# A change to a kernel

A Trainium2 kernel in Tile for eight cores. Each change is traced through the code before it is run; then its result is given, and at the end why.

## The inputs

From the reference program:

~~~python
kernel_name = 'mk_xattn_seq_d1_seqx_r4_64a91f'
~~~

The reference program's inputs, by name, type and shape, before any split over the cores:

~~~text
x: bfloat16 [16, 112, 320]
ctx_2048: bfloat16 [16, 375, 512]
fside_S_0: bfloat16 [112]
L0_xattn_W_q: bfloat16 [320, 320]
L0_xattn_W_k: bfloat16 [512, 320]
L0_xattn_W_v: bfloat16 [512, 320]
L0_xattn_W_k_ip: bfloat16 [512, 320]
L0_xattn_W_v_ip: bfloat16 [512, 320]
L0_xattn_W_out: bfloat16 [320, 320]
L0_xattn_b_out: bfloat16 [320]
~~~

## The kernel

This version passes the check below.

~~~python
from contextlib import ExitStack
from concourse import mybir
from concourse.libnrt import (
    PhysicalAddress,
    get_dma_mask_from_physical,
    logical_to_physical_core_id,
)
F32 = mybir.dt.float32
BF = mybir.dt.bfloat16
ACT = mybir.ActivationFunctionType
ALU = mybir.AluOpType
AX = mybir.AxisListType
ET = mybir.EngineType
S, C, E, H, DH, T, NIP = 112, 320, 512, 20, 16, 371, 4
TB = 124
NT = (124, 124, 123)
VW_ = 21
CH = 4
CW = CH * S
CS = (128, 128, 64)
LSC = 2.0 ** 20
GROUPS = [list(range(8))]
def input_shard_spec():
    b8 = ("core_a", "core_b", "hbm")
    return {"x": (b8, None, None), "ctx_2048": (b8, None, None)}
def kernel(tc, ins, outs):
    nc = tc.nc
    x, ctx, fside = ins["x"], ins["ctx_2048"], ins["fside_S_0"]
    W = {k: ins["L0_xattn_" + k] for k in ("W_q", "W_k", "W_v", "W_k_ip", "W_v_ip", "W_out", "b_out")}
    out = outs[0]
    PE, V, A, G, SP = nc.tensor, nc.vector, nc.scalar, nc.gpsimd, nc.sync
    with ExitStack() as st:
        sb = st.enter_context(tc.sbuf_pool(name="sb", bufs=1))
        ps_s = st.enter_context(tc.psum_pool(name="ps_s", bufs=3))
        ps_y = st.enter_context(tc.psum_pool(name="ps_y", bufs=2))
        ps_m = st.enter_context(tc.psum_pool(name="ps_m", bufs=2))
        ps_r = st.enter_context(tc.psum_pool(name="ps_r", bufs=1))
        def t(shape, dt, name):
            return sb.tile(shape, dt, name=name)
        def bank(kind, shape, dt=F32):
            return {"s": ps_s, "y": ps_y, "m": ps_m, "r": ps_r}[kind].tile(shape, dt, name=kind)
        cx = [t([TB, 3, E], BF, f"cx{b}") for b in range(2)]
        ip_sb = t([8, E], BF, "ip_sb")
        wk = t([128, 4, C], BF, "wk")
        wv = t([128, 4, C + 8], BF, "wv")
        wki = t([128, 4, C], BF, "wki")
        wvi = t([128, 4, C], BF, "wvi")
        wq = t([80, 4, C], BF, "wq")
        wo = t([128, 3, C], BF, "wo")
        x_sb = t([S, 2, C], BF, "x_sb")
        bb = t([1, C], BF, "bb")
        fs_b = t([S, 1], BF, "fs_b")
        fs = t([S, 1], F32, "fs")
        wz = t([128, 512], BF, "wz")
        ident = t([128, 128], BF, "ident")
        m8 = t([128, 8], F32, "m8")
        ones = t([128, 1], BF, "ones")
        onr = t([1, S], BF, "onr")
        NPT = 3
        PT = [t([TB, 3, CW + 16], BF, f"PT{i}") for i in range(NPT)]
        PR = [t([TB, 3, CW + 16], BF, f"PR{i}") for i in range(NPT)]
        kT = [t([128, 3, 3 * TB], BF, f"kT{b}") for b in range(2)]
        qb = [t([128, 3, 8, S], BF, f"qb{b}") for b in range(2)]
        va = [t([TB, 3, H, VW_], BF, f"va{b}") for b in range(2)]
        gat = [t([S, 7, C], BF, f"gat{b}") for b in range(2)]
        cT = [t([128, 4, 3 * TB], BF, f"cT{b}") for b in range(2)]
        U = [[t([TB, 3 * TB], BF, f"U{b}{i}") for i in range(3)] for b in range(2)]
        xT = t([80, 4, 2 * S], BF, "xT")
        qT = t([128, 3, 2 * S], BF, "qT")
        ipn = t([8, E], BF, "ipn")
        sq = t([8, E], F32, "sq")
        n2 = t([8, 1], F32, "n2")
        ipT = t([128, 4, 8], BF, "ipT")
        bdk = t([128, 3, 2, 8, 4], BF, "bdk")
        bdv = t([128, 3, 2, 8, 4], BF, "bdv")
        aip = t([S, 2, 80], F32, "aip")
        VWt = [t([80, C], BF, f"VW{b}") for b in range(2)]
        osb = [t([S, C], BF, f"osb{b}") for b in range(2)]
        oview = out.rearrange("(r b) s c -> b s r c", b=2)
        def w512(w):
            return w[:, :].rearrange("(k p) c -> p k c", p=128)
        R = {}
        def setup():
            cv = ctx[0, 0:372, :].rearrange("(p j) e -> p j e", j=3)
            SP.dma_start(out=cx[0][:, 0:2, :], in_=cv[:, 0:2, :])
            A.dma_start(out=x_sb[:, 0, :], in_=x[0, :, :])
            SP.dma_start(out=cx[0][:, 2, :], in_=cv[:, 2, :])
            A.dma_start(out=wq[:], in_=W["W_q"][:, :].rearrange("(k p) c -> p k c", p=80))
            A.preload_act_table_set("natural_log_exp_and_others")
            SP.dma_start(out=wk[:], in_=w512(W["W_k"]))
            SP.dma_start(out=wv[:, :, 0:C], in_=w512(W["W_v"]))
            SP.dma_start(out=cx[1][:], in_=ctx[1, 0:372, :].rearrange("(p j) e -> p j e", j=3))
            SP.dma_start(out=x_sb[:, 1, :], in_=x[1, :, :])
            SP.dma_start(out=wki[:], in_=w512(W["W_k_ip"]))
            SP.dma_start(out=wvi[:], in_=w512(W["W_v_ip"]))
            SP.dma_start(out=wo[:, 0:2, :], in_=W["W_out"][0:256, :].rearrange("(k p) c -> p k c", p=128))
            SP.dma_start(out=wo[0:64, 2, :], in_=W["W_out"][256:320, :])
            V.memset(wz[:], 0.0)
            pz = bank("y", [128, 512])
            for _ in range(6):
                PE.matmul(pz[:], lhsT=wz[:, 0:128], rhs=wz[:], start=True, stop=True)
            G.memset(ident[:], 1.0)
            G.affine_select(out=ident[:], in_=ident[:], pattern=[[-1, 128]], compare_op=ALU.is_equal,
                            fill=0.0, base=0, channel_multiplier=1)
            G.memset(m8[:], DH ** -0.5)
            G.affine_select(out=m8[:], in_=m8[:], pattern=[[-16, 8]], compare_op=ALU.is_ge,
                            fill=0.0, base=0, channel_multiplier=1)
            G.affine_select(out=m8[:], in_=m8[:], pattern=[[16, 8]], compare_op=ALU.is_ge,
                            fill=0.0, base=15, channel_multiplier=-1)
            for b in range(2):
                G.dma_start(out=ip_sb[4 * b:4 * b + 4, :], in_=ctx[b, 371:375, :])
            G.memset(ones[:], 1.0)
            G.memset(onr[:], 1.0)
            for i in range(NPT):
                G.memset(PT[i][:, :, CW:CW + 16], 0.0)
                G.memset(PR[i][:, :, CW:CW + 16], 0.0)
            for b in range(2):
                G.memset(va[b][:, :, :, 16:17], 1.0)
                G.memset(kT[b][64:128, 2, :], 0.0)
                G.memset(qb[b][64:128, 2, :, :], 0.0)
            G.dma_start(out=fs_b[:], in_=fside[:].unsqueeze(1))
            G.dma_start(out=bb[:], in_=W["b_out"][:].unsqueeze(0))
        def ctrans(b, kinds=("s", "s"), js=(0, 1, 2), pc=None):
            if pc is None:
                pc = [bank(kinds[i], [128, 2, 3 * TB], BF) for i in range(2)]
            for j in js:
                for k in range(4):
                    PE.transpose(pc[k // 2][:, k % 2, j * TB:(j + 1) * TB], cx[b][:, j, 128 * k:128 * (k + 1)], ident[0:TB, 0:TB])
            return pc
        def cevac(b, pc):
            V.tensor_copy(out=cT[b][:, 0:2, :], in_=pc[0][:])
            if b == 0:
                A.copy(out=cT[b][:, 2:4, :], in_=pc[1][:])
            else:
                V.tensor_copy(out=cT[b][:, 2:4, :], in_=pc[1][:])
        def xtrans(b, kind="m"):
            bs = slice(b * S, (b + 1) * S)
            px = bank(kind, [80, 4, S], BF)
            for k in range(4):
                PE.transpose(px[:, k, :], x_sb[:, b, 80 * k:80 * k + 80], ident[0:S, 0:S])
            V.tensor_copy(out=xT[:, :, bs], in_=px[:])
        def qproj(b, kind="m"):
            bs = slice(b * S, (b + 1) * S)
            pq = bank(kind, [128, 3, S])
            for i in range(3):
                for k in range(4):
                    PE.matmul(pq[0:CS[i], i, :], lhsT=wq[:, k, 128 * i:128 * i + CS[i]], rhs=xT[:, k, bs],
                              start=k == 0, stop=k == 3)
            return pq
        def qblk(b, i, pq):
            bs = slice(b * S, (b + 1) * S)
            n = CS[i]
            nh = n // 16
            eng, src = (V, pq[0:n, i, :]) if b == 0 else (G, qT[0:n, i, bs])
            eng.tensor_tensor(out=qb[b][0:n, i, 0:nh, :], in0=src.unsqueeze(1).broadcast_to([n, nh, S]),
                              in1=m8[0:n, 0:nh].unsqueeze(2).broadcast_to([n, nh, S]), op=ALU.mult)
        def qcopy(b, pq):
            bs = slice(b * S, (b + 1) * S)
            A.copy(out=qT[:, 0:2, bs], in_=pq[:, 0:2, :])
            A.copy(out=qT[0:64, 2, bs], in_=pq[0:64, 2, :])
        def kproj(b, i, kind="m"):
            pk = bank(kind, [128, 3 * TB])
            for k in range(4):
                PE.matmul(pk[0:CS[i]], lhsT=wk[:, k, 128 * i:128 * i + CS[i]], rhs=cT[b][:, k, :], start=k == 0, stop=k == 3)
            A.copy(out=kT[b][0:CS[i], i, :], in_=pk[0:CS[i]])
        def gram(b, i, kind="m"):
            pg = bank(kind, [TB, 3 * TB])
            for k in range(4):
                PE.matmul(pg[:, i * TB:], lhsT=cT[b][:, k, i * TB:(i + 1) * TB], rhs=cT[b][:, k, i * TB:], start=k == 0, stop=k == 3)
            V.tensor_copy(out=U[b][i][:, i * TB:(i + 1) * TB], in_=pg[:, i * TB:(i + 1) * TB])
            if i < 2:
                A.mul(out=U[b][i][:, (i + 1) * TB:], in_=pg[:, (i + 1) * TB:], mul=2.0)
        def vproj(b, j, kind="m"):
            pv = bank(kind, [TB, C + 8])
            for k in range(4):
                PE.matmul(pv[:], lhsT=cT[b][:, k, j * TB:(j + 1) * TB], rhs=wv[:, k, :], start=k == 0, stop=k == 3)
            A.copy(out=va[b][:, j, :, 0:16], in_=pv[:, 0:C].rearrange("p (h d) -> p h d", d=16))
            V.tensor_copy(out=va[b][:, j, :, 17:21], in_=pv[:, C + 4 * b:C + 4 * b + 4].unsqueeze(1).broadcast_to([TB, H, 4]))
        def ip_norm():
            V.tensor_tensor(out=sq[:], in0=ip_sb[:], in1=ip_sb[:], op=ALU.mult)
            V.tensor_reduce(out=n2[:], in_=sq[:], axis=AX.X, op=ALU.add)
            V.tensor_scalar(out=n2[:], in0=n2[:], scalar1=1e-24, scalar2=None, op0=ALU.max)
            A.activation(out=n2[:], in_=n2[:], func=ACT.Ln, scale=LSC)
            A.activation(out=n2[:], in_=n2[:], func=ACT.Exp, scale=-0.5)
            V.tensor_scalar(out=ipn[:], in0=ip_sb[:], scalar1=n2[:], scalar2=0.5 * LSC, op0=ALU.mult, op1=ALU.mult)
        def ip_trans(kind="m"):
            pt = bank(kind, [128, 8, 8], BF)
            for k in range(4):
                PE.transpose(pt[:, k, :], ip_sb[:, 128 * k:128 * (k + 1)], ident[0:8, 0:8])
                PE.transpose(pt[:, 4 + k, :], ipn[:, 128 * k:128 * (k + 1)], ident[0:8, 0:8])
            V.tensor_copy(out=wv[:, :, C:C + 8], in_=pt[:, 4:8, :])
            V.tensor_copy(out=ipT[:], in_=pt[:, 0:4, :])
        def ip_kv(wt, bd, kind="m"):
            pk = bank(kind, [128, 3, 2, 4])
            for i in range(3):
                for k in range(4):
                    PE.matmul(pk[0:CS[i], i], lhsT=wt[:, k, 128 * i:128 * i + CS[i]], rhs=ipT[:, k, :], start=k == 0, stop=k == 3)
            for i in range(3):
                n, nh = CS[i], CS[i] // 16
                for b in range(2):
                    V.tensor_tensor(out=bd[0:n, i, b, 0:nh, :], in0=pk[0:n, i, b, :].unsqueeze(1).broadcast_to([n, nh, 4]),
                                    in1=m8[0:n, 0:nh].unsqueeze(2).broadcast_to([n, nh, 4]), op=ALU.mult)
        def ip_score(b, kind="m"):
            pa = bank(kind, [S, 80])
            for i in range(3):
                n, nh = CS[i], CS[i] // 16
                PE.matmul(pa[:, 32 * i:32 * i + 4 * nh], lhsT=qT[0:n, i, b * S:(b + 1) * S], rhs=bdk[0:n, i, b, 0:nh, :], start=True, stop=True)
            V.tensor_copy(out=aip[:, b, :], in_=pa[:])
        def ip_vw(b, kind="m"):
            pw = bank(kind, [80, C])
            for i in range(3):
                n, nh = CS[i], CS[i] // 16
                PE.matmul(pw[32 * i:32 * i + 4 * nh, :], lhsT=bdv[0:n, i, b, 0:nh, :], rhs=wo[0:n, i, :], start=True, stop=True)
            A.mul(out=VWt[b][:], in_=pw[:], mul=DH ** 0.5)
        def scores(b, c, nb):
            i, half = c // 2, c % 2
            for j in range(3):
                s_ = bank("s", [128, 512])
                PE.matmul(s_[0:NT[j], 0:CW], lhsT=kT[b][:, i, j * TB:j * TB + NT[j]],
                          rhs=qb[b][:, i, 4 * half:4 * half + 4, :], start=True, stop=True)
                A.activation(out=PT[nb][0:NT[j], j, 0:CW], in_=s_[0:NT[j], 0:CW], func=ACT.Exp)
        def ymul(b, nb, j):
            P_, Q_ = PT[nb], PR[nb]
            y_ = bank("y", [128, 512])
            for i2 in range(j + 1):
                PE.matmul(y_[0:NT[j], 0:CW], lhsT=U[b][i2][0:NT[i2], j * TB:j * TB + NT[j]],
                          rhs=P_[0:NT[i2], i2, 0:CW], start=i2 == 0, stop=i2 == j)
            V.tensor_tensor(out=Q_[0:NT[j], j, 0:CW], in0=y_[0:NT[j], 0:CW], in1=P_[0:NT[j], j, 0:CW], op=ALU.mult)
        def pv_(b, c, nb):
            for hh in range(CH):
                h = CH * c + hh
                for j in range(3):
                    PE.matmul(R[b][:, h * VW_:(h + 1) * VW_], lhsT=PT[nb][0:NT[j], j, hh * S:hh * S + 128],
                              rhs=va[b][0:NT[j], j, h, :], start=j == 0, stop=j == 2)
        def presum(nb):
            Q_ = PR[nb]
            G.tensor_tensor(out=Q_[:, 0, 0:CW], in0=Q_[:, 0, 0:CW], in1=Q_[:, 1, 0:CW], op=ALU.add)
            G.tensor_tensor(out=Q_[0:NT[2], 0, 0:CW], in0=Q_[0:NT[2], 0, 0:CW], in1=Q_[0:NT[2], 2, 0:CW], op=ALU.add)
        def nsq(b, c, nb, js):
            for hh in range(CH):
                h = CH * c + hh
                for j in js:
                    PE.matmul(R[b][:, 420 + h:421 + h], lhsT=PR[nb][0:NT[j], j, hh * S:hh * S + 128],
                              rhs=ones[0:NT[j], :], start=j == 0, stop=j == js[-1])
        tl = [dict() for _ in range(2)]
        def tail_a(b):
            d, r = tl[b], R[b]
            rv = r[0:S, 0:420].rearrange("p (h w) -> p h w", w=VW_)
            rz = d["rz"] = t([S, H], F32, f"rz{b}")
            V.reciprocal(out=rz[:], in_=rv[:, :, 16])
            at = d["at"] = t([S, H, DH], BF, f"at{b}")
            V.tensor_tensor(out=at[:], in0=rv[:, :, 0:16], in1=rz[:].unsqueeze(2).broadcast_to([S, H, DH]), op=ALU.mult)
            rz2 = d["rz2"] = t([S, H], F32, f"rz2{b}")
            V.tensor_tensor(out=rz2[:], in0=rz[:], in1=rz[:], op=ALU.mult)
            gs = d["gs"] = t([S, H, 4], F32, f"gs{b}")
            V.tensor_tensor(out=gs[:], in0=rv[:, :, 17:21], in1=rz[:].unsqueeze(2).broadcast_to([S, H, 4]), op=ALU.mult)
        def tail_b(b):
            d, r = tl[b], R[b]
            w_ = d["w"] = t([S, H], F32, f"w{b}")
            V.tensor_tensor(out=w_[:], in0=r[0:S, 420:440], in1=d["rz2"][:], op=ALU.mult)
            V.tensor_scalar(out=w_[:], in0=w_[:], scalar1=1e-24, scalar2=None, op0=ALU.max)
            A.activation(out=w_[:], in_=w_[:], func=ACT.Ln, scale=LSC)
            A.activation(out=w_[:], in_=w_[:], func=ACT.Exp, scale=-0.5)
        def tail_at(b, kind="m"):
            d = tl[b]
            aT = d["aT"] = t([128, 3, S], BF, f"aT{b}")
            pa = bank(kind, [128, 3, S], BF)
            for i in range(3):
                PE.transpose(pa[0:CS[i], i, :], d["at"][:, 8 * i:8 * i + CS[i] // 16, :], ident[0:S, 0:S])
            A.copy(out=aT[:, 0:2, :], in_=pa[:, 0:2, :])
            A.copy(out=aT[0:64, 2, :], in_=pa[0:64, 2, :])
        def tail_c(b):
            d = tl[b]
            fu = d["fu"] = t([S, H, 4], F32, f"fu{b}")
            V.tensor_tensor(out=fu[:], in0=d["gs"][:], in1=d["w"][:].unsqueeze(2).broadcast_to([S, H, 4]), op=ALU.mult)
            V.tensor_tensor(out=fu[:], in0=fu[:], in1=aip[:, b, :].rearrange("p (h n) -> p h n", n=4), op=ALU.add)
            mx = d["mx"] = t([S, H], F32, f"mx{b}")
            V.tensor_reduce(out=mx[:], in_=fu[:], axis=AX.X, op=ALU.max)
            V.tensor_tensor(out=fu[:], in0=fu[:], in1=mx[:].unsqueeze(2).broadcast_to([S, H, 4]), op=ALU.subtract)
            A.activation(out=fu[:], in_=fu[:], func=ACT.Exp)
        def tail_d(b):
            d = tl[b]
            fu = d["fu"]
            sm = d["sm"] = t([S, H], F32, f"sm{b}")
            V.tensor_reduce(out=sm[:], in_=fu[:], axis=AX.X, op=ALU.add)
            V.reciprocal(out=sm[:], in_=sm[:])
            pb = d["pb"] = t([S, H, 4], BF, f"pb{b}")
            V.scalar_tensor_tensor(out=pb[:], in0=fu[:], scalar=fs[:], in1=sm[:].unsqueeze(2).broadcast_to([S, H, 4]),
                                   op0=ALU.mult, op1=ALU.mult)
        def tail_o(b, kind="m"):
            d = tl[b]
            po = d["po"] = bank(kind, [S, C])
            PE.matmul(po[:], lhsT=ident[0:S, 0:S], rhs=x_sb[:, b, :], start=True, stop=False)
            PE.matmul(po[:], lhsT=onr[:], rhs=bb[:], start=False, stop=False)
            for i in range(3):
                PE.matmul(po[:], lhsT=d["aT"][0:CS[i], i, :], rhs=wo[0:CS[i], i, :], start=False, stop=False)
        def tail_e(b, kind="m"):
            d = tl[b]
            po = d["po"]
            pp = bank(kind, [80, S], BF)
            PE.transpose(pp[:], d["pb"][:], ident[0:S, 0:S])
            pbT = t([80, S], BF, f"pbT{b}")
            V.tensor_copy(out=pbT[:], in_=pp[:])
            PE.matmul(po[:], lhsT=pbT[:], rhs=VWt[b][:], start=False, stop=True)
            V.tensor_copy(out=osb[b][:, 0:160], in_=po[:, 0:160])
            A.copy(out=osb[b][:, 160:320], in_=po[:, 160:320])
        def send(b):
            recv = cc.sems[b]
            for arm in tc.SwitchCoreId([ET.Pool]):
                base = arm.logical - arm.logical % 8
                rank = arm.logical % 8
                phys = [logical_to_physical_core_id(base + r, arm.node_id_4, trn_type="TRN2") for r in range(8)]
                assert phys[rank] == arm.pa.phys
                if rank == 0:
                    cc.wait_entry_barrier(synchronizes=[gat[b][:]])
                    n = sum(bin(get_dma_mask_from_physical(phys[r], phys[0])).count("1") for r in range(1, 8))
                    cc.wait_inc(recv, n, acquire=[gat[b][:]])
                else:
                    pa = PhysicalAddress.from_phys(phys[0], node_id=arm.node_id_4)
                    cc.remote_dma(gat[b][:, rank - 1, :], osb[b][:], remote_sem=recv, pid=pa.pnc, routing_id=pa.rid,
                                  dma_engine_mask=get_dma_mask_from_physical(phys[rank], phys[0]))
            SP.dma_start(out=oview[b][:, 0, :], in_=osb[b][:])
            SP.dma_start(out=oview[b][:, 1:8, :], in_=gat[b][:])
        with tc.manual_schedule(engines={ET.PE, ET.DVE, ET.Activation, ET.Pool, ET.SP}):
            setup()
            pc = ctrans(0, js=(0, 1))
            ctrans(0, js=(2,), pc=pc)
            cevac(0, pc)
            xtrans(0, "m")
            pq0 = qproj(0, "m")
            qblk(0, 0, pq0)
            gram(0, 0, "y")
            gram(0, 1, "y")
            kproj(0, 0, "r")
            scores(0, 0, 0)
            qblk(0, 1, pq0)
            gram(0, 2, "y")
            kproj(0, 1, "m")
            ip_norm()
            qblk(0, 2, pq0)
            qcopy(0, pq0)
            kproj(0, 2, "m")
            ip_trans("y")
            vproj(0, 0, "m")
            vproj(0, 1, "m")
            vproj(0, 2, "m")
            G.memset(gat[0][:], 0.0)
            G.memset(gat[1][:], 0.0)
            cc = st.enter_context(tc.collective(replica_groups=GROUPS, shared_outs=[g[:] for g in gat], sems=2))
            G.tensor_copy(out=fs[:], in_=fs_b[:])
            held = {}
            def f_ct1():
                held["pc"] = ctrans(1, ("m", "m"))
                cevac(1, held["pc"])
            def f_q1():
                xtrans(1)
                pq = qproj(1)
                qcopy(1, pq)
                for i in range(3):
                    qblk(1, i, None)
            fill = {
                0: [f_ct1, f_q1],
                1: [lambda: kproj(1, 0), lambda: kproj(1, 1), lambda: kproj(1, 2)],
                2: [lambda: gram(1, 0), lambda: gram(1, 1), lambda: gram(1, 2)],
                3: [lambda: vproj(1, 0), lambda: vproj(1, 1), lambda: vproj(1, 2)],
                4: [lambda: ip_kv(wki, bdk), lambda: ip_kv(wvi, bdv), lambda: ip_score(0)],
                5: [lambda: ip_vw(0), lambda: ip_score(1), lambda: ip_vw(1)],
            }
            seq = [(b, c) for b in range(2) for c in range(5)]
            for n, (b, c) in enumerate(seq):
                nb = n % NPT
                f = list(fill.get(n, []))
                def filler():
                    if f:
                        f.pop(0)()
                if c == 0:
                    R[b] = bank("r", [128, 512])
                if n + 1 < len(seq):
                    scores(*seq[n + 1], (n + 1) % NPT)
                ymul(b, nb, 0)
                filler()
                ymul(b, nb, 1)
                pv_(b, c, nb)
                filler()
                if n == 9:
                    tail_a(1)
                ymul(b, nb, 2)
                if c > 0:
                    nsq(b, c - 1, (n - 1) % NPT, (0,))
                if c < 4:
                    presum(nb)
                filler()
                while f:
                    filler()
                if n == 5:
                    tail_at(0)
                    tail_c(0)
                    tail_d(0)
                if n == 6:
                    tail_o(0)
                    tail_e(0)
                    send(0)
                if c == 4:
                    if b == 0:
                        tail_a(0)
                    else:
                        tail_at(1)
                        tail_o(1)
                    nsq(b, c, nb, (0, 1, 2))
                    tail_b(b)
            tail_c(1)
            tail_d(1)
            tail_e(1)
            send(1)
~~~

## The check

Each version is built for the chip and then run in the instruction-level simulator with its race detector on. The run must end, and the outputs must be finite and agree with the reference within bounds. A version can fail by a data race, a semaphore race, a deadlock, NaN or inf, wrong values, a read of memory that it has not written, or a refusal by the build. The simulator fills memory that was never written with NaN and refuses most reads of bytes that still belong to an earlier tile. Tile gives a tile its slot at its first write; tiles of one tag take their slots in the order in which the code first writes them, while other ready work may be reordered; a deadlock over slots is found when the kernel is built.

## Change 1, to the kernel above

~~~diff
--- before.py
+++ after.py
@@ -80,59 +80,58 @@
         def w512(w):
             return w[:, :].rearrange("(k p) c -> p k c", p=128)
         R = {}
+        held = {}
         def setup():
-            cv = ctx[0, 0:372, :].rearrange("(p j) e -> p j e", j=3)
-            SP.dma_start(out=cx[0][:, 0:2, :], in_=cv[:, 0:2, :])
+            cv = [ctx[b, 0:372, :].rearrange("(p j) e -> p j e", j=3) for b in range(2)]
+            SP.dma_start(out=cx[0][:, 0, :], in_=cv[0][:, 0, :])
             A.dma_start(out=x_sb[:, 0, :], in_=x[0, :, :])
-            SP.dma_start(out=cx[0][:, 2, :], in_=cv[:, 2, :])
-            A.dma_start(out=wq[:], in_=W["W_q"][:, :].rearrange("(k p) c -> p k c", p=80))
+            SP.dma_start(out=cx[0][:, 1, :], in_=cv[0][:, 1, :])
+            A.dma_start(out=cx[0][:, 2, :], in_=cv[0][:, 2, :])
+            SP.dma_start(out=wq[:], in_=W["W_q"][:, :].rearrange("(k p) c -> p k c", p=80))
+            SP.dma_start(out=wk[:], in_=w512(W["W_k"]))
             A.preload_act_table_set("natural_log_exp_and_others")
-            SP.dma_start(out=wk[:], in_=w512(W["W_k"]))
+            SP.dma_start(out=x_sb[:, 1, :], in_=x[1, :, :])
             SP.dma_start(out=wv[:, :, 0:C], in_=w512(W["W_v"]))
-            SP.dma_start(out=cx[1][:], in_=ctx[1, 0:372, :].rearrange("(p j) e -> p j e", j=3))
-            SP.dma_start(out=x_sb[:, 1, :], in_=x[1, :, :])
+            SP.dma_start(out=cx[1][:], in_=cv[1])
             SP.dma_start(out=wki[:], in_=w512(W["W_k_ip"]))
             SP.dma_start(out=wvi[:], in_=w512(W["W_v_ip"]))
             SP.dma_start(out=wo[:, 0:2, :], in_=W["W_out"][0:256, :].rearrange("(k p) c -> p k c", p=128))
             SP.dma_start(out=wo[0:64, 2, :], in_=W["W_out"][256:320, :])
             V.memset(wz[:], 0.0)
             pz = bank("y", [128, 512])
-            for _ in range(6):
+            for _ in range(4):
                 PE.matmul(pz[:], lhsT=wz[:, 0:128], rhs=wz[:], start=True, stop=True)
             G.memset(ident[:], 1.0)
             G.affine_select(out=ident[:], in_=ident[:], pattern=[[-1, 128]], compare_op=ALU.is_equal,
                             fill=0.0, base=0, channel_multiplier=1)
+            for b in range(2):
+                G.dma_start(out=ip_sb[4 * b:4 * b + 4, :], in_=ctx[b, 371:375, :])
             G.memset(m8[:], DH ** -0.5)
             G.affine_select(out=m8[:], in_=m8[:], pattern=[[-16, 8]], compare_op=ALU.is_ge,
                             fill=0.0, base=0, channel_multiplier=1)
             G.affine_select(out=m8[:], in_=m8[:], pattern=[[16, 8]], compare_op=ALU.is_ge,
                             fill=0.0, base=15, channel_multiplier=-1)
-            for b in range(2):
-                G.dma_start(out=ip_sb[4 * b:4 * b + 4, :], in_=ctx[b, 371:375, :])
-            G.memset(ones[:], 1.0)
-            G.memset(onr[:], 1.0)
+            G.dma_start(out=fs_b[:], in_=fside[:].unsqueeze(1))
+            G.dma_start(out=bb[:], in_=W["b_out"][:].unsqueeze(0))
             for i in range(NPT):
                 G.memset(PT[i][:, :, CW:CW + 16], 0.0)
                 G.memset(PR[i][:, :, CW:CW + 16], 0.0)
             for b in range(2):
                 G.memset(va[b][:, :, :, 16:17], 1.0)
                 G.memset(kT[b][64:128, 2, :], 0.0)
-                G.memset(qb[b][64:128, 2, :, :], 0.0)
-            G.dma_start(out=fs_b[:], in_=fside[:].unsqueeze(1))
-            G.dma_start(out=bb[:], in_=W["b_out"][:].unsqueeze(0))
-        def ctrans(b, kinds=("s", "s"), js=(0, 1, 2), pc=None):
-            if pc is None:
-                pc = [bank(kinds[i], [128, 2, 3 * TB], BF) for i in range(2)]
+                G.memset(qb[b][64:128, 2, :, :].bitcast(F32), 0.0)
+            G.memset(ones[:], 1.0)
+            G.memset(onr[:], 1.0)
+            G.memset(gat[0][:].bitcast(F32), 0.0)
+            G.memset(gat[1][:].bitcast(F32), 0.0)
+            held["cc"] = st.enter_context(tc.collective(replica_groups=GROUPS, shared_outs=[g[:] for g in gat], sems=2))
+            G.tensor_copy(out=fs[:], in_=fs_b[:])
+        def ctr_half(b, pc, half, js=(0, 1, 2)):
             for j in js:
-                for k in range(4):
-                    PE.transpose(pc[k // 2][:, k % 2, j * TB:(j + 1) * TB], cx[b][:, j, 128 * k:128 * (k + 1)], ident[0:TB, 0:TB])
-            return pc
-        def cevac(b, pc):
-            V.tensor_copy(out=cT[b][:, 0:2, :], in_=pc[0][:])
-            if b == 0:
-                A.copy(out=cT[b][:, 2:4, :], in_=pc[1][:])
-            else:
-                V.tensor_copy(out=cT[b][:, 2:4, :], in_=pc[1][:])
+                for k in (2 * half, 2 * half + 1):
+                    PE.transpose(pc[half][:, k % 2, j * TB:(j + 1) * TB], cx[b][:, j, 128 * k:128 * (k + 1)], ident[0:TB, 0:TB])
+        def cev(b, pc, half, eng):
+            (V.tensor_copy if eng is V else A.copy)(out=cT[b][:, 2 * half:2 * half + 2, :], in_=pc[half][:])
         def xtrans(b, kind="m"):
             bs = slice(b * S, (b + 1) * S)
             px = bank(kind, [80, 4, S], BF)
@@ -146,18 +145,14 @@
                 for k in range(4):
                     PE.matmul(pq[0:CS[i], i, :], lhsT=wq[:, k, 128 * i:128 * i + CS[i]], rhs=xT[:, k, bs],
                               start=k == 0, stop=k == 3)
-            return pq
-        def qblk(b, i, pq):
+            A.copy(out=qT[:, 0:2, bs], in_=pq[:, 0:2, :])
+            A.copy(out=qT[0:64, 2, bs], in_=pq[0:64, 2, :])
+        def qblk(b, i, eng, h0=0, h1=8):
             bs = slice(b * S, (b + 1) * S)
             n = CS[i]
-            nh = n // 16
-            eng, src = (V, pq[0:n, i, :]) if b == 0 else (G, qT[0:n, i, bs])
-            eng.tensor_tensor(out=qb[b][0:n, i, 0:nh, :], in0=src.unsqueeze(1).broadcast_to([n, nh, S]),
-                              in1=m8[0:n, 0:nh].unsqueeze(2).broadcast_to([n, nh, S]), op=ALU.mult)
-        def qcopy(b, pq):
-            bs = slice(b * S, (b + 1) * S)
-            A.copy(out=qT[:, 0:2, bs], in_=pq[:, 0:2, :])
-            A.copy(out=qT[0:64, 2, bs], in_=pq[0:64, 2, :])
+            h1 = min(h1, n // 16)
+            eng.tensor_tensor(out=qb[b][0:n, i, h0:h1, :], in0=qT[0:n, i, bs].unsqueeze(1).broadcast_to([n, h1 - h0, S]),
+                              in1=m8[0:n, h0:h1].unsqueeze(2).broadcast_to([n, h1 - h0, S]), op=ALU.mult)
         def kproj(b, i, kind="m"):
             pk = bank(kind, [128, 3 * TB])
             for k in range(4):
@@ -212,13 +207,12 @@
                 n, nh = CS[i], CS[i] // 16
                 PE.matmul(pw[32 * i:32 * i + 4 * nh, :], lhsT=bdv[0:n, i, b, 0:nh, :], rhs=wo[0:n, i, :], start=True, stop=True)
             A.mul(out=VWt[b][:], in_=pw[:], mul=DH ** 0.5)
-        def scores(b, c, nb):
+        def score(b, c, nb, j):
             i, half = c // 2, c % 2
-            for j in range(3):
-                s_ = bank("s", [128, 512])
-                PE.matmul(s_[0:NT[j], 0:CW], lhsT=kT[b][:, i, j * TB:j * TB + NT[j]],
-                          rhs=qb[b][:, i, 4 * half:4 * half + 4, :], start=True, stop=True)
-                A.activation(out=PT[nb][0:NT[j], j, 0:CW], in_=s_[0:NT[j], 0:CW], func=ACT.Exp)
+            s_ = bank("s", [128, 512])
+            PE.matmul(s_[0:NT[j], 0:CW], lhsT=kT[b][:, i, j * TB:j * TB + NT[j]],
+                      rhs=qb[b][:, i, 4 * half:4 * half + 4, :], start=True, stop=True)
+            A.activation(out=PT[nb][0:NT[j], j, 0:CW], in_=s_[0:NT[j], 0:CW], func=ACT.Exp)
         def ymul(b, nb, j):
             P_, Q_ = PT[nb], PR[nb]
             y_ = bank("y", [128, 512])
@@ -243,22 +237,24 @@
                     PE.matmul(R[b][:, 420 + h:421 + h], lhsT=PR[nb][0:NT[j], j, hh * S:hh * S + 128],
                               rhs=ones[0:NT[j], :], start=j == 0, stop=j == js[-1])
         tl = [dict() for _ in range(2)]
+        def rview(b):
+            return R[b][0:S, 0:420].rearrange("p (h w) -> p h w", w=VW_)
+        def tail_z(b):
+            d, rv = tl[b], rview(b)
+            ez = d["ez"] = t([S, H], F32, f"ez{b}")
+            zc = d["zc"] = t([S, H], F32, f"zc{b}")
+            V.tensor_copy(out=zc[:], in_=rv[:, :, 16])
+            V.scalar_tensor_tensor(out=ez[:], in0=zc[:], scalar=1e-24, in1=zc[:], op0=ALU.mult, op1=ALU.mult)
         def tail_a(b):
-            d, r = tl[b], R[b]
-            rv = r[0:S, 0:420].rearrange("p (h w) -> p h w", w=VW_)
+            d, rv = tl[b], rview(b)
             rz = d["rz"] = t([S, H], F32, f"rz{b}")
-            V.reciprocal(out=rz[:], in_=rv[:, :, 16])
+            V.reciprocal(out=rz[:], in_=d["zc"][:])
             at = d["at"] = t([S, H, DH], BF, f"at{b}")
             V.tensor_tensor(out=at[:], in0=rv[:, :, 0:16], in1=rz[:].unsqueeze(2).broadcast_to([S, H, DH]), op=ALU.mult)
-            rz2 = d["rz2"] = t([S, H], F32, f"rz2{b}")
-            V.tensor_tensor(out=rz2[:], in0=rz[:], in1=rz[:], op=ALU.mult)
-            gs = d["gs"] = t([S, H, 4], F32, f"gs{b}")
-            V.tensor_tensor(out=gs[:], in0=rv[:, :, 17:21], in1=rz[:].unsqueeze(2).broadcast_to([S, H, 4]), op=ALU.mult)
         def tail_b(b):
             d, r = tl[b], R[b]
             w_ = d["w"] = t([S, H], F32, f"w{b}")
-            V.tensor_tensor(out=w_[:], in0=r[0:S, 420:440], in1=d["rz2"][:], op=ALU.mult)
-            V.tensor_scalar(out=w_[:], in0=w_[:], scalar1=1e-24, scalar2=None, op0=ALU.max)
+            V.tensor_tensor(out=w_[:], in0=r[0:S, 420:440], in1=d["ez"][:], op=ALU.max)
             A.activation(out=w_[:], in_=w_[:], func=ACT.Ln, scale=LSC)
             A.activation(out=w_[:], in_=w_[:], func=ACT.Exp, scale=-0.5)
         def tail_at(b, kind="m"):
@@ -272,7 +268,7 @@
         def tail_c(b):
             d = tl[b]
             fu = d["fu"] = t([S, H, 4], F32, f"fu{b}")
-            V.tensor_tensor(out=fu[:], in0=d["gs"][:], in1=d["w"][:].unsqueeze(2).broadcast_to([S, H, 4]), op=ALU.mult)
+            V.tensor_tensor(out=fu[:], in0=rview(b)[:, :, 17:21], in1=d["w"][:].unsqueeze(2).broadcast_to([S, H, 4]), op=ALU.mult)
             V.tensor_tensor(out=fu[:], in0=fu[:], in1=aip[:, b, :].rearrange("p (h n) -> p h n", n=4), op=ALU.add)
             mx = d["mx"] = t([S, H], F32, f"mx{b}")
             V.tensor_reduce(out=mx[:], in_=fu[:], axis=AX.X, op=ALU.max)
@@ -283,10 +279,9 @@
             fu = d["fu"]
             sm = d["sm"] = t([S, H], F32, f"sm{b}")
             V.tensor_reduce(out=sm[:], in_=fu[:], axis=AX.X, op=ALU.add)
-            V.reciprocal(out=sm[:], in_=sm[:])
             pb = d["pb"] = t([S, H, 4], BF, f"pb{b}")
             V.scalar_tensor_tensor(out=pb[:], in0=fu[:], scalar=fs[:], in1=sm[:].unsqueeze(2).broadcast_to([S, H, 4]),
-                                   op0=ALU.mult, op1=ALU.mult)
+                                   op0=ALU.mult, op1=ALU.divide)
         def tail_o(b, kind="m"):
             d = tl[b]
             po = d["po"] = bank(kind, [S, C])
@@ -302,9 +297,9 @@
             pbT = t([80, S], BF, f"pbT{b}")
             V.tensor_copy(out=pbT[:], in_=pp[:])
             PE.matmul(po[:], lhsT=pbT[:], rhs=VWt[b][:], start=False, stop=True)
-            V.tensor_copy(out=osb[b][:, 0:160], in_=po[:, 0:160])
-            A.copy(out=osb[b][:, 160:320], in_=po[:, 160:320])
+            V.tensor_copy(out=osb[b][:], in_=po[:])
         def send(b):
+            cc = held["cc"]
             recv = cc.sems[b]
             for arm in tc.SwitchCoreId([ET.Pool]):
                 base = arm.logical - arm.logical % 8
@@ -323,48 +318,50 @@
             SP.dma_start(out=oview[b][:, 1:8, :], in_=gat[b][:])
         with tc.manual_schedule(engines={ET.PE, ET.DVE, ET.Activation, ET.Pool, ET.SP}):
             setup()
-            pc = ctrans(0, js=(0, 1))
-            ctrans(0, js=(2,), pc=pc)
-            cevac(0, pc)
+            pc0 = [bank("s", [128, 2, 3 * TB], BF) for _ in range(2)]
             xtrans(0, "m")
-            pq0 = qproj(0, "m")
-            qblk(0, 0, pq0)
+            ctr_half(0, pc0, 0)
+            cev(0, pc0, 0, V)
+            ctr_half(0, pc0, 1)
+            ip_norm()
+            cev(0, pc0, 1, A)
+            qproj(0, "m")
+            qblk(0, 0, V, 0, 4)
             gram(0, 0, "y")
+            kproj(0, 0, "r")
             gram(0, 1, "y")
-            kproj(0, 0, "r")
-            scores(0, 0, 0)
-            qblk(0, 1, pq0)
-            gram(0, 2, "y")
-            kproj(0, 1, "m")
-            ip_norm()
-            qblk(0, 2, pq0)
-            qcopy(0, pq0)
-            kproj(0, 2, "m")
-            ip_trans("y")
+            ip_trans("m")
+            gram(0, 2, "s")
+            for j in range(3):
+                score(0, 0, 0, j)
+            xtrans(1, "m")
+            qproj(1, "y")
+            for i in range(3):
+                qblk(1, i, G)
             vproj(0, 0, "m")
-            vproj(0, 1, "m")
+            vproj(0, 1, "y")
             vproj(0, 2, "m")
-            G.memset(gat[0][:], 0.0)
-            G.memset(gat[1][:], 0.0)
-            cc = st.enter_context(tc.collective(replica_groups=GROUPS, shared_outs=[g[:] for g in gat], sems=2))
-            G.tensor_copy(out=fs[:], in_=fs_b[:])
-            held = {}
-            def f_ct1():
-                held["pc"] = ctrans(1, ("m", "m"))
-                cevac(1, held["pc"])
-            def f_q1():
-                xtrans(1)
-                pq = qproj(1)
-                qcopy(1, pq)
-                for i in range(3):
-                    qblk(1, i, None)
+            qblk(0, 0, V, 4, 8)
+            def f_ct1(half):
+                if half == 0:
+                    held["pc"] = [bank("m", [128, 2, 3 * TB], BF) for i in range(2)]
+                ctr_half(1, held["pc"], half)
+                cev(1, held["pc"], half, (V, A)[half])
             fill = {
-                0: [f_ct1, f_q1],
-                1: [lambda: kproj(1, 0), lambda: kproj(1, 1), lambda: kproj(1, 2)],
-                2: [lambda: gram(1, 0), lambda: gram(1, 1), lambda: gram(1, 2)],
-                3: [lambda: vproj(1, 0), lambda: vproj(1, 1), lambda: vproj(1, 2)],
-                4: [lambda: ip_kv(wki, bdk), lambda: ip_kv(wvi, bdv), lambda: ip_score(0)],
-                5: [lambda: ip_vw(0), lambda: ip_score(1), lambda: ip_vw(1)],
+                0: [lambda: kproj(0, 1), lambda: (qblk(0, 1, V), qblk(0, 2, V))],
+                1: [lambda: f_ct1(0), lambda: f_ct1(1), lambda: kproj(0, 2)],
+                2: [lambda: kproj(1, 0), lambda: gram(1, 0)],
+                3: [lambda: gram(1, 1), lambda: gram(1, 2), lambda: vproj(1, 0)],
+                4: [lambda: vproj(1, 1), lambda: vproj(1, 2)],
+                5: [lambda: kproj(1, 1), lambda: ip_kv(wki, bdk)],
+                6: [lambda: ip_score(0), lambda: ip_kv(wvi, bdv), lambda: kproj(1, 2)],
+                7: [lambda: ip_vw(0), lambda: ip_score(1)],
+                8: [lambda: ip_vw(1)],
+            }
+            tails = {
+                6: lambda: (tail_at(0), tail_c(0), tail_d(0)),
+                7: lambda: tail_o(0),
+                8: lambda: (tail_e(0), send(0)),
             }
             seq = [(b, c) for b in range(2) for c in range(5)]
             for n, (b, c) in enumerate(seq):
@@ -373,37 +370,35 @@
                 def filler():
                     if f:
                         f.pop(0)()
+                def nxt(j):
+                    if n + 1 < len(seq):
+                        score(*seq[n + 1], (n + 1) % NPT, j)
                 if c == 0:
                     R[b] = bank("r", [128, 512])
-                if n + 1 < len(seq):
-                    scores(*seq[n + 1], (n + 1) % NPT)
                 ymul(b, nb, 0)
+                nxt(0)
                 filler()
                 ymul(b, nb, 1)
+                nxt(1)
+                nxt(2)
                 pv_(b, c, nb)
                 filler()
                 if n == 9:
-                    tail_a(1)
+                    tail_z(1)
                 ymul(b, nb, 2)
                 if c > 0:
                     nsq(b, c - 1, (n - 1) % NPT, (0,))
                 if c < 4:
                     presum(nb)
-                filler()
                 while f:
                     filler()
-                if n == 5:
-                    tail_at(0)
-                    tail_c(0)
-                    tail_d(0)
-                if n == 6:
-                    tail_o(0)
-                    tail_e(0)
-                    send(0)
+                if n in tails:
+                    tails[n]()
                 if c == 4:
                     if b == 0:
-                        tail_a(0)
-                    else:
+                        tail_z(0)
+                    tail_a(b)
+                    if b == 1:
                         tail_at(1)
                         tail_o(1)
                     nsq(b, c, nb, (0, 1, 2))
~~~

### Trace

1. The diff, in order.
 - `held` moves up, above `setup`. The loads of `cx[0]`, `wq`, `wk` and `x_sb[:, 1]` are split and reordered. The warm-up matmuls drop from 6 to 4.
 - The GpSimd memsets are reordered. Those of `qb[b][64:128, 2]` and of `gat` use `.bitcast(F32)`. The collective and the copy into `fs` move into `setup`.
 - `ctrans`/`cevac` become `ctr_half`/`cev`. `qproj` now does the copy to `qT`, and `qblk` reads `qT` with a head range.
 - `scores` becomes `score`, one `j` at a time, on tag `s`.
 - `tail_z` is new (`zc`, `ez`). `tail_a` loses `rz2` and `gs`. `tail_b` takes its maximum against `ez`. `tail_c` reads `rview(b)`, which is PSUM tag `r`. `tail_d` divides.
 - `tail_e` evacuates with one VectorE copy. `send` takes `cc` from `held`.
 - The prologue, `fill`, `tails` and the loop body are reordered.

2. Loads and memsets. `cv[0][:, 0..2, :]` in three DMAs covers all of `cx[0]`, and `cx[1]` takes `cv[1]` of the same shape `[124, 3, 512]`. A `gat` row has 7·320 = 2240 bf16, or 1120 words. A `qb` slice row has 8·112 = 896 bf16, or 448 words. Both bitcasts have even counts, and zero has the same bits in either dtype. `fs` is copied after the DMA into `fs_b`. Closed.

3. Are the transposes and evacuations complete? `ctr_half(b, pc, half)` covers k = 0, 1 and then 2, 3, with `k % 2` inside `pc[half]`. `cev` writes `cT[b][:, 2*half:2*half+2, :]`. Both halves run before `gram(0, 0)`. For batch 1 they are the first two entries of `fill[1]`, ahead of `kproj(1, 0)` in `fill[2]`. Each bf16 tile takes 2·372·2 = 1488 bytes, inside one 2 KiB bank. Closed.

4. Does `qblk` on GpSimd touch PSUM? The Trainium skill on PSUM says GpSimd cannot. The source is now always `qT[0:n, i, bs]` in SBUF, written by the two `A.copy` lines in `qproj`, which both batches run before their blocks. `h1 = min(8, 4)` for i = 2 gives heads 0 to 4 on 64 partitions, as before. Closed.

5. Does each score have its keys and queries?
 - (0,0) needs `kT[0][:, 0]` and heads 0:4; both are written before the loop.
 - (0,1), issued at n=0, needs heads 4:8, written by `qblk(0, 0, V, 4, 8)`.
 - (0,2), at n=1, needs chunk 1. `fill[0]` gives `kproj(0, 1)` and `qblk(0, 1, V)`.
 - (0,4), at n=3, needs `kproj(0, 2)` from `fill[1]`.
 - (1,0), at n=4, needs `kproj(1, 0)` from `fill[2]`.
 - (1,2), at n=6, needs `kproj(1, 1)` from `fill[5]`.
 - (1,4), at n=8, needs `kproj(1, 2)` from `fill[6]`.
 All are written before they are read. `gram(1, *)` and `vproj(1, *)` end in `fill[4]`, before n=5.

6. Image-prompt pieces. `bdk` is made in `fill[5]`. `ip_score(0)` in `fill[6]` precedes `tail_c(0)` in `tails[6]`. `bdv` comes in `fill[6]`, `ip_vw(0)` in `fill[7]`, and `tail_e(0)` in `tails[8]`. `ip_score(1)` and `ip_vw(1)` precede the final tail. No name is read before it is written.

7. Is the new arithmetic equal? Formerly gs·w = (g/z)·(max(N/z², 1e-24)·LSC)^(-1/2). Now it is g·(max(N, 1e-24·z²)·LSC)^(-1/2). Multiplying inside the root by z² cancels the 1/z, with z a positive sum of exponentials. The values agree. `ez` has both tensor inputs in SBUF (`zc`), so it avoids two PSUM inputs, and in `tail_b` only `r` is PSUM. `ALU.divide` in `scalar_tensor_tensor`: the Trainium skill names a divide ALU operation but does not say whether this form is accepted. This stays a small open point.

8. Who holds the `r` bank, and until when? `ps_r` has `bufs=1`, and the pools take 3+2+2+1 = 8 banks, all of PSUM. On tag `r` there are three tiles, in order of first write:
 - the `kproj(0, 0, "r")` tile, released after its `A.copy`;
 - `R[0]`, first written by `pv_` at n=0;
 - `R[1]`, created at n=5 by `if c == 0: R[b] = bank("r", [128, 512])` and first written by `pv_(1, 0, nb)` in that trip.
 So `R[1]` can take the bank only when every accessor of `R[0]` has finished.

9. The accessors of `R[0]` after n=4. In the old code `tail_a(0)` copied columns 17:21, scaled, into SBUF `gs` at n=4, and `tail_b(0)` read 420:440 at n=4. Nothing later touched `R[0]`. Now `gs` is gone and `tail_c` has
 `V.tensor_tensor(out=fu[:], in0=rview(b)[:, :, 17:21], in1=d["w"]...)`,
 where `rview(0)` indexes `R[0]`, still the old tile. `tails` calls `tail_c(0)` at n=6. So the last read of `R[0]` is on VectorE at n=6, one whole trip after the first write of `R[1]`.

10. Can VectorE reach that read early? The loop is inside `tc.manual_schedule` over all five engines, so each queue keeps the written order. In trip n=5:
 - PE: `ymul(1, 2, 0)`, `score` j=0, filler `kproj(1, 1)`, `ymul(…, 1)`, `score` j=1 and 2, then `pv_(1, 0)`, then filler `ip_kv(wki, bdk)`, then the matmuls of `ymul(…, 2)`.
 - VectorE: the product for j=0, the product for j=1, then the `bdk` multiplies, which read the `pk` bank that PE writes after `pv_`. Next is the product of `ymul(…, 2)`, which also reads a bank written after `pv_`. Only in trip n=6 does `tail_c(0)` come.
 PE's `pv_(1, 0)` waits for the release of `R[0]`. The release waits for VectorE's `tail_c(0)`. `tail_c(0)` stands behind the `bdk` multiplies, and those wait for `ip_kv` on PE, behind `pv_(1, 0)`. The cycle is closed.

11. Could something break it? A second `r` slot would, but `bufs=1`. A read before n=5 would, but `tails` has no key 4 or 5. Reordering PE or VectorE would, but both engines are in the manual set. Even apart from the queues, `tail_c(0)` needs `aip[:, 0, :]`, from `ip_score(0)` at n=6, for its second instruction only. The first is blocked solely by VectorE order, and that is fixed.

12. Does batch 1 show the same fault? No third `R` tile follows, so the read of `R[1]` in `tail_c(1)` is harmless. The `m` bank of `tail_o(0)` is held from n=7 to `tail_e(0)` at n=8. `tail_e` needs one more `m` slot, and `ip_vw(1)` between them uses and frees the second. With two slots this closes.

13. Weighing. The `r` slot cycle is certain on every schedule the written order allows, and slot allocation finds it at build time, before any value is computed. Arithmetic, coverage and the other tags hold. The divide form is the only competing doubt, and it is weak. The forecast is a deadlock: `R[1]`'s first write at n=5 against the read of `R[0]` in `tail_c(0)` at n=6.

Verdict before the run: it deadlocks (chance of passing: 3 in 100).

### Result

The version deadlocked.

~~~text
concourse.bass_interp.DeadlockException: Deadlock detected!
Tile r_640 (needed by I-663, InstMatmult from kernel.py::227) is waiting for a slot of tag 'r' (without tag= or offset=, a tile's tag is its name) of pool 'ps_r' (bufs=1); all of that tag's slots are held by r_349.
If the tiles on a line above must be live at the same time, raise bufs= for their tag or give some of them another tag.
Core 0, ins I-664, InstMatmult from kernel.py::227 deadlocked waiting for instruction I-663, InstMatmult from kernel.py::227 to start in instruction I-664
Core 0, ins I-665, InstMatmult from kernel.py::227 deadlocked waiting for instruction I-664, InstMatmult from kernel.py::227 to start in instruction I-665
Core 0, ins I-670, InstMatmult from kernel.py::227 deadlocked waiting for instruction I-665, InstMatmult from kernels/tile_own_5
~~~

## Trying a fix

Step 10 found this cycle. In the message `r_640` is `R[1]`, needed by I-663, the first `pv_(1, 0)` matmul, and holder `r_349` is `R[0]`. A repair must end batch 0's reads in trip n=4; only batch 0 has a successor on tag `r`.

~~~diff
--- before.py
+++ after.py
@@ -252,4 +252,9 @@
             at = d["at"] = t([S, H, DH], BF, f"at{b}")
             V.tensor_tensor(out=at[:], in0=rv[:, :, 0:16], in1=rz[:].unsqueeze(2).broadcast_to([S, H, DH]), op=ALU.mult)
+            d["g"] = rv[:, :, 17:21]
+            if b == 0:
+                gs = t([S, H, 4], F32, "gs0")
+                V.tensor_copy(out=gs[:], in_=d["g"])
+                d["g"] = gs[:]
         def tail_b(b):
             d, r = tl[b], R[b]
@@ -269,5 +274,5 @@
             d = tl[b]
             fu = d["fu"] = t([S, H, 4], F32, f"fu{b}")
-            V.tensor_tensor(out=fu[:], in0=rview(b)[:, :, 17:21], in1=d["w"][:].unsqueeze(2).broadcast_to([S, H, 4]), op=ALU.mult)
+            V.tensor_tensor(out=fu[:], in0=d["g"], in1=d["w"][:].unsqueeze(2).broadcast_to([S, H, 4]), op=ALU.mult)
             V.tensor_tensor(out=fu[:], in0=fu[:], in1=aip[:, b, :].rearrange("p (h n) -> p h n", n=4), op=ALU.add)
             mx = d["mx"] = t([S, H], F32, f"mx{b}")
~~~

`tail_a(0)` copies columns 17:21 after the last `pv_` of batch 0, so `tail_b(0)` at n=4 becomes the last reader of `R[0]`, ahead of `pv_(1, 0)`. The copy costs 320 bytes per partition, less than the two former `gs` tiles. The other PSUM tags release each slot before its next use in written order. The remaining risk is a hidden fault in values, since the new root form and `ALU.divide` have not yet been computed; it looks small. Chance of passing: 88 in 100.

The patched version stopped with an error in the simulator.

~~~text
concourse.bass_interp.WorkerFailure: Worker process crashed during simulation: 1 (exit code 1), 2 (exit code 1), 3 (exit code 1), 4 (exit code 1), 5 (exit code 1), 6 (exit code 1), 7 (exit code 1), 8 (exit code 1)
Worker 1 raised NotImplementedError: DVE TensorScalarPtr wait:S[DVE_88]>=72 out=[dt.bfloat16@pb0_788_set:[[80, 112], [1, 80]]] in=[dt.float32@fu0_779_set:[[80, 112], [1, 80]], dt.float32@fs_121_set:[[1, 112], [1, 1]], dt.float32@sm0_786_set:[[20, 112], [1, 20], [0, 4]]] op0=AluOpType.mult reverse0=False op1=AluOpType.divide reverse1=False apply_transpose=False is_tensor_scalar_addr=False is_scalar_tensor_tensor=True is_tensor_tensor_scan=False negate_second_output=False  update:S[DVE_88]++1 layer=timed_kernel: divide has no VectorE implementation on trn2 (neuron-cc rejects it); use GpSimd
(The other workers' errors are in this exception's `raised`, and on stderr.)
~~~

### A second try, on top of the first

The first fault is gone: the build found no cycle over `r`, and a second fault that it hid now shows. The simulator reached the `scalar_tensor_tensor` of `tail_d(0)`, with output `pb0_788`, inputs `fu0_779`, `fs_121` and `sm0_786`, and `op1=AluOpType.divide`. The message says that divide has no VectorE implementation on trn2. The change set this off by dropping `V.reciprocal(out=sm[:], in_=sm[:])` and turning `op1` from multiply into divide. `tail_d(1)` runs the same lines, and no other printed line divides. A repair that keeps the step on VectorE must supply fu·fs/sm from operations that VectorE has. The kernel that passed did so with the reciprocal and a multiply. The message also names GpSimd, but that would put the step on the Pool queue and rest on a form not printed here.

~~~diff
--- before.py
+++ after.py
@@ -285,7 +285,8 @@
             sm = d["sm"] = t([S, H], F32, f"sm{b}")
             V.tensor_reduce(out=sm[:], in_=fu[:], axis=AX.X, op=ALU.add)
+            V.reciprocal(out=sm[:], in_=sm[:])
             pb = d["pb"] = t([S, H, 4], BF, f"pb{b}")
             V.scalar_tensor_tensor(out=pb[:], in0=fu[:], scalar=fs[:], in1=sm[:].unsqueeze(2).broadcast_to([S, H, 4]),
-                                   op0=ALU.mult, op1=ALU.divide)
+                                   op0=ALU.mult, op1=ALU.mult)
         def tail_o(b, kind="m"):
             d = tl[b]
~~~

Both batches share `tail_d`, so the restored reciprocal and multiply remove every divide, and both forms ran in the passing kernel. The sum holds at least one exponential of zero, so it is at least 1 and its reciprocal is finite. No tile or slot is added. What remains unproved is everything after `tail_d(0)`: the output matmuls, the two sends, batch 1's tail, and the values from the maximum against `ez`. Their coverage and order recount cleanly. Chance of passing: 90 in 100.

The patched version passed the check.

The run confirms both patches together, in the build and in the simulator; the patched version was not run on a chip. The patch cures both faults. It gives up the direct PSUM read in `tail_c(0)`, costing one copy and one SBUF tile, and the fused divide in both batches. `tail_c(1)` still reads `R[1]` directly, so the rest of the change stands. No other place needs mending. The first try said that a repair must end batch 0's reads in trip n=4. That is stricter than the rule: a last read at n=5 would also do if no engine had to pass `pv_(1, 0)` or work behind it to reach that read.

## Why change 1 failed

The deciding rule, that a slot is kept until its tile's last access, comes from the message and the code. The original kernel was protected by `gs`, which `tail_a(0)` filled from `rv[:, :, 17:21]` at n=4, so no later trip read `R[0]`.

The second fault has its own rule, which comes from the simulator's message: on trn2 VectorE has no implementation of `ALU.divide`. The check's build let the `scalar_tensor_tensor` with `op1=ALU.divide` through and the simulator refused it; the message adds that neuron-cc rejects it. The original `tail_d` was protected by `V.reciprocal` followed by a multiply.

On a chip. The build stops while the instructions are being ordered, so no program exists and nothing reaches a chip.

The trace in hindsight. The forecast was right. Steps 8 to 10 decided it, and the message confirms the tag, the single slot and a waiting matmul. Step 7 called the divide form a small open point and step 13 called the doubt weak, but it was a second fault hidden by the first. Step 13 was also wrong to say that the arithmetic holds, since the divide in `tail_d` cannot run on VectorE. The patched version passes, which bears out the root form of step 7 within the check's bounds and step 12 on the `m` slots.

To carry over. When a change drops an early copy of a tile and reads the tile itself later, find the first write of the tile that takes its slot next; with `bufs=1` that is the next tile of the tag. Where the engine order is fixed, check that the late read does not stand behind work that waits on that write. A deadlock found at build time says nothing of the operations behind it, so settle whether the engine has each newly used operation as a separate question.
